# A change to a kernel

A Trainium2 kernel in raw Bass. Each change is traced through the code before it is run; then its result is given, and at the end why.

## The inputs

From the reference program:

~~~python
kernel_name = 'mk_gnn_resnorm_d4_gnn_r8_45e8c2'
~~~

The reference program's inputs, by name, type and shape:

~~~text
x: float32 [6250, 128]
src: int32 [206250]
dst: int32 [206250]
edge_type_8: int32 [206250]
edge_weight1: float32 [206250, 1]
node_vec1: float32 [6250, 1]
L0_gnn_W1: float32 [128, 128]
L0_gnn_b1: float32 [128]
L0_gnn_W2: float32 [128, 128]
L0_gnn_b2: float32 [128]
L0_gnn_eps: float32 [1]
L0_gnn_gamma: float32 [128]
L0_gnn_beta: float32 [128]
L1_gnn_bn0_gamma: float32 [128]
L1_gnn_bn0_beta: float32 [128]
L1_gnn_W1: float32 [128, 128]
L1_gnn_b1: float32 [128]
L1_gnn_bn1_gamma: float32 [128]
L1_gnn_bn1_beta: float32 [128]
L1_gnn_W2: float32 [128, 128]
L1_gnn_b2: float32 [128]
L1_gnn_bn2_gamma: float32 [128]
L1_gnn_bn2_beta: float32 [128]
L2_gnn_W1: float32 [8, 128, 128]
L2_gnn_root1: float32 [128, 128]
L2_gnn_b1: float32 [128]
L2_gnn_W2: float32 [8, 128, 128]
L2_gnn_root2: float32 [128, 128]
L2_gnn_b2: float32 [128]
L2_gnn_W3: float32 [8, 128, 128]
L2_gnn_root3: float32 [128, 128]
L2_gnn_b3: float32 [128]
L2_gnn_res_w: float32 [128, 128]
L2_gnn_res_b: float32 [128]
L3_gnn_W_lin: float32 [128, 128]
L3_gnn_a: float32 [256]
L3_gnn_gamma: float32 [128]
L3_gnn_beta: float32 [128]
~~~

## The kernel

This version passes the check below. Parts that the changes do not touch are left out, as marked.

~~~python
import concourse.bass as bass
from concourse import mybir
from contextlib import ExitStack
F32 = mybir.dt.float32
I32 = mybir.dt.int32
U32 = mybir.dt.uint32
ALU = mybir.AluOpType
ACT = mybir.ActivationFunctionType
AX = mybir.AxisListType
P = 128
N, E, D, REL = 6250, 206250, 128, 8
TILES = -(-N // P)
NPAD = TILES * P
LAST = N - (TILES - 1) * P
UNROLL = 16
HALF = UNROLL // 2
COLS = -(-E // (P * UNROLL)) * UNROLL
LASTCOLS = E - (P - 1) * COLS
CHUNKS = -(-(E // P + TILES) // UNROLL) * UNROLL
TURNS = CHUNKS // UNROLL
WIDE = CHUNKS * 4
ACCW = NPAD + P
PER = CHUNKS // P
PSLOTS = 2
ROW = D + 2
# ... lines 26 to 31 stand in the diff
class Stage(ExitStack):
    number = 0
    def __init__(self, nc):
        super().__init__()
        self.nc, self.own = nc, []
        Stage.number += 1
    def sem(self, name):
        self.own.append(self.nc.alloc_semaphore(f"{name}_{Stage.number}"))
        return self.own[-1]
    def sems(self, *names):
        return [self.sem(name) for name in names]
    def __exit__(self, *failure):
        super().__exit__(*failure)
        if self.own:
            self.nc.clear_and_free_semaphores(self.own)
            self.nc.all_engine_barrier()
class Memory:
    def __init__(self, nc, cs):
# ... lines 50 to 56 stand in the diff
        self.tile_of = sb("tile_of", [1, CHUNKS], I32)
        self.iota = sb("iota", [P, P])
        self.part = sb("part", [P, 1])
# ... lines 60 to 67 stand in the diff
        self.eps = self.small[:, 511:512]
        self.rows = sb("rows", [P, UNROLL, ROW])
        self.hot = sb("hot", [P, UNROLL, P])
        self.idx = sb("idx", [P, UNROLL], I32)
        self.recs = sb("recs", [P, UNROLL, 4])
        self.psum = [cs.enter_context(nc.psum_tensor(f"ps{i}", [P, 512], F32)) for i in range(8)]
        self.gathered = [cs.enter_context(nc.semaphore(f"gathered{u}")) for u in range(UNROLL)]
        self.gathered_to = 0
        self.written = [cs.enter_context(nc.semaphore(f"written{h}")) for h in range(2)]
        self.records = nc.dram_tensor("records", [CHUNKS * P + COLS, 4], F32, kind="Internal").ap()
        self.map = nc.dram_tensor("map", [CHUNKS], I32, kind="Internal").ap()
        self.edge_row = sb("edge_row", [P, CHUNKS], I32)
        self.edge_norm = sb("edge_norm", [P, CHUNKS])
        self.turned = sb("turned", [P, 2, P])
        self.kind = sb("kind", [P, PSLOTS, REL])
        self.count = sb("count", [P, (TILES + 1) * REL])
        self.dinv = sb("dinv", [P, TILES + 1])
        self.weights = sb("weights", [P, REL * D])
# ... lines 86 to 92 stand in the diff
        made = cs.sem("made")
        block = cs.enter_context(nc.Block())
        @block.gpsimd
        def _(pool):
            pool.iota(m.iota[:, :], [[1, P]], base=0, channel_multiplier=0, allow_small_or_imprecise_dtypes=True)
            pool.iota(m.part[:, :], [[0, 1]], base=0, channel_multiplier=1, allow_small_or_imprecise_dtypes=True)
            pool.memset(m.eps, LN_EPS)
            pool.memset(m.mean[:, :], 1.0 / D)
            pool.memset(m.ones[:, :], 1.0).then_inc(made, 1)
            pool.wait_ge(made, 1)
            pool.affine_select(out=m.ident[:, :], in_=m.ones[:, :], compare_op=ALU.is_equal, fill=0.0,
                               base=0, pattern=[[-1, P]], channel_multiplier=1)
            pool.affine_select(out=m.before[:, :], in_=m.ones[:, :], compare_op=ALU.is_gt, fill=0.0,
                               base=0, pattern=[[1, P]], channel_multiplier=-1)
def load_edges(nc, m, src, dst, etype, weight):
    raw = [m.big[0][:, k * COLS:(k + 1) * COLS] for k in range(4)]
    src_i, dst_i, type_i = (r.bitcast(I32) for r in raw[:3])
    rec = m.big[1][:, 0:4 * COLS].rearrange("p (c f) -> p c f", f=4)
    bin_f = m.big[2][:, 0:COLS]
    bin_i = m.big[3][:, 0:COLS].bitcast(I32)
    place_i = m.big[3][:, COLS:2 * COLS].bitcast(I32)
    with Stage(nc) as cs:
        blank, loaded, split, built, stored = cs.sems("blank", "loaded", "split", "built", "stored")
        block = cs.enter_context(nc.Block())
        @block.sync
        def _(sp):
            sp.wait_ge(blank, 4)
            for t, f in ((dst_i, dst), (src_i, src), (type_i, etype), (raw[3], weight)):
                for a, b in ((0, 112), (112, P - 1)):
                    sp.dma_start(t[a:b, :], f[a * COLS:b * COLS].rearrange("(p c) -> p c", c=COLS)).then_inc(loaded, 16)
                sp.dma_start(t[P - 1:P, 0:LASTCOLS],
                             f[(P - 1) * COLS:E].rearrange("(p c) -> p c", p=1)).then_inc(loaded, 16)
            sp.wait_ge(built, 2)
            sp.dma_start(m.records[0:CHUNKS * P, :].rearrange("(p c) f -> p (c f)", p=P), m.big[4][:, :]).then_inc(stored, 16)
            sp.wait_ge(stored, 16)
        @block.gpsimd
        def _(pool):
            empty = m.big[4][:, :].rearrange("p (c f) -> p c f", f=4)
            pool.memset(empty[:, :, :], 0.0).then_inc(built, 1)
            pool.wait_ge(built, 1)
            pool.memset(empty[:, :, 1], -1.0).then_inc(built, 1)
        @block.vector
        def _(dve):
# ... lines 136 to 138 left out
            dve.memset(raw[3][:, LASTCOLS:COLS], 0.0).then_inc(blank, 1)
            dve.wait_ge(loaded, 16 * 12)
# ... lines 141 to 148 left out
def sort_edges(nc, m):
# ... lines 150 to 153 left out
    slot = m.big[3][:, 0:COLS]
# ... lines 155 to 159 left out
    rec = m.big[1][:, 0:4 * COLS].rearrange("p (c f) -> p c f", f=4)
    total = m.small[:, 0:TILES]
    first = m.small[:, 64:64 + TILES]
# ... lines 163 to 171 left out
    with Stage(nc) as cs:
        made, counted, summed, step, mapped, map_out, map_in = cs.sems("made", "counted", "summed", "step", "mapped", "map_out", "map_in")
        block = cs.enter_context(nc.Block())
        @block.gpsimd
        def _(pool):
            pool.iota(bin_no, [[1, TILES]], base=0, channel_multiplier=0, allow_small_or_imprecise_dtypes=True).then_inc(made, 1)
            pool.iota(chunk_no, [[1, PER]], base=0, channel_multiplier=PER, allow_small_or_imprecise_dtypes=True).then_inc(made, 1)
            pool.iota(behind, [[1, COLS]], base=CHUNKS * P, channel_multiplier=0, allow_small_or_imprecise_dtypes=True).then_inc(made, 1)
            pool.memset(one, 1.0).then_inc(made, 1)
        @block.tensor
        def _(pe):
            pe.wait_ge(counted, TILES)
            pe.matmul(before_ps, m.before[:, :], total, start=True, stop=True).then_inc(summed, 1)
            pe.matmul(total_ps, m.ones[:, :], total, start=True, stop=True).then_inc(summed, 1)
        @block.vector
        def _(dve):
            steps = [0]
# ... lines 189 to 233 left out
        def _(sp):
            sp.wait_ge(mapped, 1)
            sp.dma_start(m.map.rearrange("(p c) -> p c", p=P), map_i).then_inc(map_out, 16)
            sp.wait_ge(map_out, 16)
            sp.dma_start(m.tile_of[0:1, :], m.map.rearrange("(p c) -> p c", p=1)).then_inc(map_in, 16)
            sp.wait_ge(map_in, 16)
    with Stage(nc) as cs:
        staged, begun = cs.sems("staged", "begun")
        written = m.written
        block = cs.enter_context(nc.Block())
        @block.scalar
        def _(act):
            def stage(i, h):
                act.copy(m.idx[:, h * HALF:(h + 1) * HALF], row_i[:, bass.ds(i * UNROLL + h * HALF, HALF)]).then_inc(staged, 1)
                act.copy(m.recs[:, h * HALF:(h + 1) * HALF, :], rec[:, bass.ds(i * UNROLL + h * HALF, HALF), :]).then_inc(staged, 1)
            stage(0, 0)
            stage(0, 1)
            with act.Fori(1, COLS // UNROLL) as i:
                for h in range(2):
                    act.wait_ge(written[h], 16 * HALF * i)
                    stage(i, h)
            for h in range(2):
                act.wait_ge(written[h], 16 * HALF * (COLS // UNROLL))
        @block.gpsimd
        def _(pool):
            with pool.Fori(0, COLS // UNROLL) as i:
                for h in range(2):
                    pool.wait_ge(staged, 4 * i + 2 * h + 2)
                    pool.sem_inc(begun, 1)
                    for u in range(h * HALF, (h + 1) * HALF):
                        pool.indirect_dma_start(m.records, bass.IndirectOffsetOnAxis(ap=m.idx[:, u:u + 1].bitcast(U32), axis=0),
                                                m.recs[:, u, :], None).then_inc(written[h], 16)
    with Stage(nc) as cs:
        back = cs.sem("back")
        block = cs.enter_context(nc.Block())
        rec = m.big[0][:, :].rearrange("p (c f) -> p c f", f=4)
        @block.sync
        def _(sp):
            sp.dma_start(m.big[0][:, :], m.records[0:CHUNKS * P, :].rearrange("(p c) f -> p (c f)", p=P)).then_inc(back, 16)
# ... lines 273 to 279 stand in the diff
            act.wait_ge(back, 16)
            act.copy(m.edge_type[:, :], rec[:, :, 2])
            act.copy(m.edge_w[:, :], rec[:, :, 3])
    with Stage(nc) as cs:
        done = cs.sem("done")
        block = cs.enter_context(nc.Block())
# ... lines 286 to 292 stand in the diff
            dve.tensor_copy(m.edge_row[:, :], row_f)
def gather_sum(nc, m, table, rows_of, acc, weight=None, scale_rows=None, count=False, norm=False):
    with Stage(nc) as cs:
        staged, begun, ready, product, added = cs.sems("staged", "begun", "ready", "product", "added")
        scaled, counted, typed, turned, copied, looked, found, mine = cs.sems("scaled", "counted", "typed", "turned", "copied", "looked", "found", "mine")
        gathered, before = m.gathered, m.gathered_to
        m.gathered_to += 16 * TURNS
        block = cs.enter_context(nc.Block())
        side = m.psum[4:4 + PSLOTS]
        turn_ps = m.psum[6:8]
        @block.scalar
        def _(act):
            with act.Fori(0, TURNS) as i:
                for u in range(UNROLL):
                    if u % HALF == 0:
                        act.wait_ge(product, i * UNROLL + u + HALF)
                        act.copy(m.idx[:, u:u + HALF], rows_of[:, bass.ds(i * UNROLL + u, HALF)]).then_inc(staged, 1)
                    if scale_rows is not None:
                        act.wait_ge(gathered[u], before + 16 * (i + 1))
                        act.activation(m.rows[:, u, 0:D], m.rows[:, u, 0:D], ACT.Copy,
                                       scale=scale_rows[:, bass.ds(i * UNROLL + u, 1)]).then_inc(scaled, 1)
                    if norm:
                        act.wait_ge(turned, i * UNROLL + u + 1)
                        act.wait_ge(looked, i * UNROLL + u + 1)
                        act.copy(m.turned[:, u % 2, :], turn_ps[u % 2][:, 0:P]).then_inc(copied, 1)
        @block.gpsimd
        def _(pool):
            with pool.Fori(0, TURNS) as i:
                for h in range(2):
                    pool.wait_ge(staged, 2 * i + h + 1)
                    pool.sem_inc(begun, 1)
                    for u in range(h * HALF, (h + 1) * HALF):
                        pool.indirect_dma_start(m.rows[:, u, 0:D], None, table,
                                                bass.IndirectOffsetOnAxis(ap=m.idx[:, u:u + 1].bitcast(U32), axis=0),
                                                ).then_inc(gathered[u], 16)
        @block.tensor
        def _(pe):
            pe.sem_inc(product, UNROLL)
            pe.sem_inc(added, PSLOTS)
            pe.sem_inc(counted, PSLOTS)
            pe.sem_inc(looked, 2)
            pe.sem_inc(found, PSLOTS)
            pe.sem_inc(copied, 2)
            with pe.Fori(0, TURNS) as i:
                if norm:
                    _, tiles = nc.values_load_multi_w_load_instructions(
                        m.tile_of[0:1, bass.ds(i * UNROLL, UNROLL)], engines=[pe.engine], min_val=0, max_val=TILES,
                        skip_runtime_bounds_check_because="a chunk's tile counts bins, of which there are TILES")
                def look_up(u):
                    pe.wait_ge(copied, 2 + i * UNROLL + u + 1)
                    pe.wait_ge(found, i * UNROLL + u + 1)
# ... lines 344 to 365 left out
        def _(dve):
            with dve.Fori(0, TURNS) as i:
                _, tiles = nc.values_load_multi_w_load_instructions(
                    m.tile_of[0:1, bass.ds(i * UNROLL, UNROLL)], engines=[dve.engine], min_val=0, max_val=TILES,
                    skip_runtime_bounds_check_because="a chunk's tile counts bins, of which there are TILES")
                def add(u):
# ... lines 372 to 376 left out
                    if count:
                        dve.wait_ge(mine, i * UNROLL + u + 1)
                        dve.wait_ge(counted, PSLOTS + i * UNROLL + u)
                        at = m.count[:, bass.ds(tiles[u] * REL, REL)]
# ... lines 381 to 383 left out
                    at = acc[:, bass.ds(tiles[u] * P, P)]
# ... lines 385 to 403 left out
def linear(nc, m, w, x, out, func=ACT.Identity, bias=0.0, times=None):
    with Stage(nc) as cs:
        product, taken = cs.sems("product", "taken")
        block = cs.enter_context(nc.Block())
        @block.tensor
        def _(pe):
            pe.sem_inc(taken, 2)
            with pe.Fori(0, BLKS // 2) as j:
                for k in range(2):
                    pe.wait_ge(taken, 2 * j + k + 1)
                    pe.matmul(m.psum[k][:, 0:BLK], w, x[:, bass.ds((2 * j + k) * BLK, BLK)],
                              start=True, stop=True).then_inc(product, 1)
        @block.scalar
        def _(act):
            with act.Fori(0, BLKS // 2) as j:
                for k in range(2):
                    act.wait_ge(product, 2 * j + k + 1)
                    act.activation(out[:, bass.ds((2 * j + k) * BLK, BLK)], m.psum[k][:, 0:BLK], func,
                                   bias=bias).then_inc(taken, 1)
        if times is not None:
            @block.vector
            def _(dve):
                with dve.Fori(0, BLKS // 2) as j:
                    for k in range(2):
                        dve.wait_ge(taken, 2 * j + k + 3)
                        at = out[:, bass.ds((2 * j + k) * BLK, BLK)]
                        dve.tensor_tensor(at, at, times[:, bass.ds((2 * j + k) * BLK, BLK)], ALU.mult)
SETS = 4
def write_table(nc, m, x, width, stage, store, scale=None):
    step = min(width, 512)
    banks = width // step
    with Stage(nc) as cs:
        held, product, taken = cs.sems("held", "product", "taken")
        stored = [cs.sem(f"stored{k}") for k in range(SETS)]
        block = cs.enter_context(nc.Block())
        turns = TILES // SETS
        assert turns * SETS + 1 == TILES
        @block.vector
        def _(dve):
            def tile(j, k):
                dve.wait_ge(product, (j * SETS + k + 1) * banks)
                dve.tensor_copy(m.hot[:, k, :], x[:, bass.ds((j * SETS + k) * P, P)]).then_inc(held, 1)
            dve.sem_inc(product, SETS * banks)
            with dve.Fori(0, turns) as j:
                for k in range(SETS):
                    tile(j, k)
            tile(turns, 0)
# ... lines 451 to 490 left out
def batch_norm(nc, m, x, out, gamma, beta, func=ACT.Identity):
# ... lines 492 to 495 left out
    mv, std, rstd, scale, shift = (m.bnc[:, 6 * parts + o:6 * parts + o + n] for o, n in ((0, 2), (2, 1), (3, 1), (4, 1), (5, 1)))
    with Stage(nc) as cs:
        step, rooted, ready = cs.sems("step", "rooted", "ready")
        block = cs.enter_context(nc.Block())
# ... lines 500 to 514 left out
        def _(act):
            act.wait_ge(step, parts + 1)
            act.activation(std, mv[:, 1:2], ACT.Sqrt, bias=m.eps).then_inc(rooted, 1)
            act.wait_ge(ready, 1)
            act.activation(out[:, 0:NPAD], x[:, 0:NPAD], func, bias=shift, scale=scale)
def combine(nc, m, parts):
    with Stage(nc) as cs:
        step = cs.sem("step")
        block = cs.enter_context(nc.Block())
        @block.vector
        def _(dve):
            for n, (out, in0, scalar, in1, op0, op1) in enumerate(parts):
                if n:
                    dve.wait_ge(step, n)
                dve.scalar_tensor_tensor(out, in0, scalar, in1, op0, op1).then_inc(step, 1)
def layer_norm(nc, m, x, out, tmp):
    with Stage(nc) as cs:
        mean, centred, squared, var, rooted, inverse, done = cs.sems("mean", "centred", "squared", "var", "rooted", "inverse", "done")
        block = cs.enter_context(nc.Block())
        sq = [tmp[:, k * BLK:(k + 1) * BLK] for k in range(2)]
        std = [tmp[:, (2 + k) * BLK:(3 + k) * BLK] for k in range(2)]
        at = lambda a, j, k: a[:, bass.ds((2 * j + k) * BLK, BLK)]
# ... lines 537 to 571 left out
def turn_tiles(nc, m, source, target):
    with Stage(nc) as cs:
        held, turned, taken = cs.sems("held", "turned", "taken")
        block = cs.enter_context(nc.Block())
# ... lines 576 to 578 left out
        def _(dve):
            dve.sem_inc(turned, group)
            with dve.Fori(0, group) as j:
                for k in range(group):
                    dve.wait_ge(turned, j * group + k + 1)
                    dve.tensor_copy(m.hot[:, k, :], source[:, bass.ds((j * group + k) * P, P)]).then_inc(held, 1)
        @block.tensor
        def _(pe):
            pe.sem_inc(taken, group)
            with pe.Fori(0, group) as j:
                for k in range(group):
                    pe.wait_ge(held, j * group + k + 1)
                    pe.wait_ge(taken, j * group + k + 1)
                    pe.transpose(m.psum[k][:, 0:P], m.hot[:, k, :], m.ident[:, :]).then_inc(turned, 1)
        @block.scalar
        def _(act):
            with act.Fori(0, group) as j:
                for k in range(group):
                    act.wait_ge(turned, group + j * group + k + 1)
                    act.copy(target[:, bass.ds((j * group + k) * P, P)], m.psum[k][:, 0:P]).then_inc(taken, 1)
def load_vectors(nc, m, a):
    with Stage(nc) as cs:
        clear, loaded, done = cs.sems("clear", "loaded", "done")
        block = cs.enter_context(nc.Block())
# ... lines 603 to 606 left out
        def _(dve):
            dve.memset(x_rows[:, full, :], 0.0).then_inc(clear, 1)
            dve.wait_ge(loaded, 16 * (len(VECTORS) + 1))
            dve.tensor_scalar(m.one_eps, m.one_eps, 1.0, None, ALU.add)
        @block.sync
        def _(sp):
            with nc.allow_non_contiguous_dma("a word to a partition"):
                for n, name in enumerate(VECTORS):
                    sp.dma_start(m.par[:, n:n + 1], a[name].rearrange("(p o) -> p o", o=1)).then_inc(loaded, 16)
                sp.dma_start(m.one_eps, a["L0_gnn_eps"].rearrange("(p o) -> p o", o=1).to_broadcast([P, 1])).then_inc(loaded, 16)
            sp.dma_start(x_rows[:, 0:full, :], a["x"][0:full * P, :].rearrange("(t p) d -> p t d", p=P)).then_inc(done, 16)
            sp.wait_ge(clear, 1)
            sp.dma_start(x_rows[0:LAST, full, :], a["x"][full * P:N, :]).then_inc(done, 16)
            sp.wait_ge(done, 32)
def load(nc, m, pairs, zero=()):
    with Stage(nc) as cs:
        loaded = cs.sem("loaded")
        block = cs.enter_context(nc.Block())
        @block.sync
        def _(sp):
            for out, in_ in pairs:
                sp.dma_start(out, in_).then_inc(loaded, 16)
            if pairs:
                sp.wait_ge(loaded, 16 * len(pairs))
        if zero:
            @block.vector
            def _(dve):
                for z in zero:
                    dve.memset(z, 0.0)
def degrees(nc, m, wide):
    with Stage(nc) as cs:
        step, rooted, spread, product, taken = cs.sems("step", "rooted", "spread", "product", "taken")
        block = cs.enter_context(nc.Block())
# ... lines 640 to 658 left out
        def _(act):
            act.wait_ge(step, 1)
            act.activation(m.dinv[:, :], m.dinv[:, :], ACT.Sqrt, bias=1.0).then_inc(rooted, 1)
            with act.Fori(0, group) as j:
                for k in range(group):
                    act.wait_ge(product, group + j * group + k + 1)
                    act.copy(wide[:, bass.ds((j * group + k) * P, P)], m.psum[k][:, 0:P]).then_inc(taken, 1)
        @block.tensor
        def _(pe):
            pe.sem_inc(taken, group)
            with pe.Fori(0, group) as j:
                for k in range(group):
                    pe.wait_ge(spread, j * group + k + 1)
                    pe.wait_ge(taken, j * group + k + 1)
                    pe.matmul(m.psum[k][:, 0:P], m.ones[:, :], m.hot[:, k, :], start=True, stop=True).then_inc(product, 1)
def attention_table(nc, m, x, stage, target_score):
    turns = TILES // SETS
    a_source, a_target = m.weights[:, 2 * D:3 * D], m.weights[:, 3 * D:4 * D]
    with Stage(nc) as cs:
        held, product, taken, scored = cs.sems("held", "product", "taken", "scored")
        stored = [cs.sem(f"stored{k}") for k in range(SETS)]
        block = cs.enter_context(nc.Block())
        @block.vector
        def _(dve):
            def hold(j, k):
                dve.wait_ge(product, j * SETS + k + 1)
                dve.tensor_copy(m.hot[:, k, :], x[:, bass.ds((j * SETS + k) * P, P)]).then_inc(held, 1)
            def score(j, k):
                dve.wait_ge(taken, SETS + j * SETS + k + 1)
                dve.scalar_tensor_tensor(m.hot[:, SETS + k, :], stage(k)[:, 0:D], 1.0, a_source, ALU.mult, ALU.mult,
                                         accum_out=stage(k)[:, D:D + 1]).then_inc(scored, 1)
                dve.scalar_tensor_tensor(m.hot[:, 2 * SETS + k, :], stage(k)[:, 0:D], 1.0, a_target, ALU.mult, ALU.mult,
                                         accum_out=target_score[:, bass.ds(j * SETS + k, 1)]).then_inc(scored, 1)
            dve.sem_inc(product, SETS)
            with dve.Fori(0, turns) as j:
# ... lines 694 to 697 left out
                dve.wait_ge(scored, 2 * SETS * (j + 1))
# ... lines 699 to 701 left out
        def _(pe):
            def tile(j, k):
                pe.wait_ge(held, j * SETS + k + 1)
                pe.wait_ge(taken, j * SETS + k + 1)
                pe.matmul(m.psum[k][:, 0:D], m.hot[:, k, :], m.weights[:, D:2 * D], start=True, stop=True).then_inc(product, 1)
            pe.sem_inc(taken, SETS)
# ... lines 708 to 711 left out
        @block.scalar
        def _(act):
            def tile(j, k):
                act.wait_ge(product, SETS + j * SETS + k + 1)
                act.copy(stage(k)[:, 0:D], m.psum[k][:, 0:D]).then_inc(taken, 1)
            for k in range(SETS):
                tile(0, k)
            with act.Fori(1, turns) as j:
                for k in range(SETS):
                    act.wait_ge(stored[k], 16 * j)
                    tile(j, k)
            act.wait_ge(stored[0], 16 * turns)
            tile(turns, 0)
        @block.sync
        def _(sp):
            def tile(j, k):
                sp.wait_ge(scored, 2 * (j * SETS + k + 1))
                sp.dma_start(m.att_table[bass.ds((j * SETS + k) * P, P), :], stage(k)).then_inc(stored[k], 16)
            with sp.Fori(0, turns) as j:
                for k in range(SETS):
                    tile(j, k)
            tile(turns, 0)
# ... lines 734 to 916 stand in the diff
        @block.tensor
        def _(pe):
            pe.transpose(m.psum[0][:, 0:D], W[:, 0:D], m.ident[:, :]).then_inc(turned, 1)
        @block.scalar
        def _(act):
            act.wait_ge(turned, 1)
# ... lines 923 to 943 stand in the diff
    shape = [P, TILES, D]
    view = lambda b: b.rearrange("p (t d) -> p t d", d=D)
    sums = acc[:, 0:TILES * ROW].rearrange("p (t r) -> p t r", r=ROW)
    x, y, tmp = view(x), view(y), view(tmp)
    z, mean, var = (m.small[:, 128 + 64 * n:128 + 64 * n + TILES] for n in range(3))
    gamma, beta = m.weights[:, 4 * D:5 * D], m.weights[:, 5 * D:6 * D]
    per_node = lambda v: v.unsqueeze(2).to_broadcast(shape)
    per_feature = lambda v: v.unsqueeze(1).to_broadcast(shape)
    with Stage(nc) as cs:
        step, asked, rooted, stored = cs.sems("step", "asked", "rooted", "stored")
        block = cs.enter_context(nc.Block())
        @block.vector
        def _(dve):
            steps = [0]
            def then(ins):
                steps[0] += 1
                ins.then_inc(step, 1)
                dve.wait_ge(step, steps[0])
            def norm(turn):
                then(dve.tensor_reduce(mean, y, AX.X, ALU.add))
                then(dve.tensor_scalar(mean, mean, 1.0 / D, None, ALU.mult))
                then(dve.tensor_tensor(y, y, per_node(mean), ALU.subtract))
                then(dve.tensor_tensor(tmp, y, y, ALU.mult))
                then(dve.tensor_reduce(var, tmp, AX.X, ALU.add))
                dve.tensor_scalar(var, var, 1.0 / D, None, ALU.mult).then_inc(asked, 1)
                dve.wait_ge(rooted, turn)
# ... lines 970 to 980 left out
            dve.tensor_tensor(y, y, per_node(var), ALU.mult).then_inc(asked, 1)
        @block.scalar
        def _(act):
            for turn in (1, 2):
                act.wait_ge(asked, turn)
                act.activation(var, var, ACT.Sqrt, bias=m.eps).then_inc(rooted, 1)
        @block.sync
        def _(sp):
            full = TILES - 1
            sp.wait_ge(asked, 3)
            sp.dma_start(out[0:full * P, :].rearrange("(t p) d -> p t d", p=P), y[:, 0:full, :]).then_inc(stored, 16)
            sp.dma_start(out[full * P:N, :], y[0:LAST, full, :]).then_inc(stored, 16)
            sp.wait_ge(stored, 32)
# ... lines 994 to 996 left out
def build(nc, a, out):
    with ExitStack() as cs:
        m = Memory(nc, cs)
        vec = {name: m.par[:, n:n + 1] for n, name in enumerate(VECTORS)}
        B = [b[:, 0:NPAD] for b in m.big]
# ... lines 1002 to 1008 left out
        load(nc, m, [(W[:, 0:D], a["L0_gnn_W1"]), (W[:, D:2 * D], a["L0_gnn_W2"]),
                     (B[4][:, 0:N], a["node_vec1"].rearrange("n o -> o n").to_broadcast([P, N]))],
             zero=[acc_whole, m.count[:, :], B[4][:, N:NPAD]])
# ... lines 1012 to 1052 left out
        block = cs.enter_context(nc.Block())
        @block.scalar
        def _(act):
            act.activation(out, x, ACT.Relu, bias=bias)
# ... lines 1057 to 1071 left out
~~~

## The check

Each version is built for the chip and then run in the instruction-level simulator with its race detector on. The run must end, and the outputs must be finite and agree with the reference within bounds. A version can fail by a data race, a semaphore race, a deadlock, NaN or inf, wrong values, a read of memory that it has not written, or a refusal by the build. The simulator fills memory that was never written with NaN and refuses most reads of bytes that still belong to an earlier tile. The race detector takes semaphore waits and drains, with what follows from them, as order. Queue order serves between TensorE's matmuls and transposes, except in the row-tile case below; on another engine it does not order a compute instruction's write after an earlier compute instruction's read, whatever the distance. It also counts as data races, when nothing orders them, two engines on one PSUM bank and 32-partition quadrant, reads included; two matmuls from different row tiles of one tiling mode into one bank and quadrant; and two Pool instructions in which different Q7 cores both read or both write the same 16 partitions, the cores being counted from each operand's start partition. A wait on an engine's compute instruction covers its earlier compute instructions. Most reads of SBUF or PSUM bytes last written under another tensor's name are refused, padding included.

## Change 1, to the kernel above

~~~diff
--- before.py
+++ after.py
@@ -26,6 +26,7 @@
 LN_EPS = 1e-5
 LEAK = 0.2
 LOW = -3.0e38
+FLOOR = -1.0e30
 BLK = 448
 BLKS = NPAD // BLK
 assert BLKS * BLK == NPAD and BLKS % 2 == 0
@@ -50,7 +51,7 @@
         def sb(name, shape, dt=F32):
             return cs.enter_context(nc.sbuf_tensor(name, shape, dt))
         self.big = [sb(f"big{i}", [P, WIDE]) for i in range(5)]
-        self.edge_src = sb("edge_src", [P, CHUNKS], I32)
+        self.edge_src = sb("edge_src", [P, CHUNKS + HALF], I32)
         self.edge_dst = sb("edge_dst", [P, CHUNKS])
         self.edge_type = sb("edge_type", [P, CHUNKS])
         self.edge_w = sb("edge_w", [P, CHUNKS])
@@ -60,8 +61,7 @@
         self.ident = sb("ident", [P, P])
         self.before = sb("before", [P, P])
         self.ones = sb("ones", [P, P])
-        self.shifted = sb("shifted", [P, 2, P])
-        self.seen = sb("seen", [P, HALF, 2])
+        self.target_score = sb("target_score", [P, TILES + 1])[:, :]
         self.mean = sb("mean", [P, P])
         self.small = sb("small", [P, 512])
         self.one_eps = self.small[:, 510:511]
@@ -86,7 +86,6 @@
         self.par = sb("par", [P, 24])
         self.bnc = sb("bnc", [P, 25 * 6 + 8])
         self.att_table = nc.dram_tensor("att_table", [NPAD, ROW], F32, kind="Internal").ap()
-        self.att_rows = nc.dram_tensor("att_rows", [2 * TURNS, P, HALF * ROW], F32, kind="Internal").ap()
         self.table = nc.dram_tensor("table", [REL * NPAD, D], F32, kind="Internal").ap()
 def make_constants(nc, m):
     with Stage(nc) as cs:
@@ -273,7 +272,8 @@
         @block.vector
         def _(dve):
             dve.wait_ge(back, 16)
-            dve.tensor_copy(m.edge_src[:, :], rec[:, :, 0].bitcast(I32))
+            dve.memset(m.edge_src[:, CHUNKS:], 0)
+            dve.tensor_copy(m.edge_src[:, 0:CHUNKS], rec[:, :, 0].bitcast(I32))
             dve.tensor_copy(m.edge_dst[:, :], rec[:, :, 1])
         @block.scalar
         def _(act):
@@ -286,7 +286,7 @@
         src_f, row_f = m.big[1][:, 0:CHUNKS], m.big[1][:, CHUNKS:2 * CHUNKS]
         @block.vector
         def _(dve):
-            dve.tensor_copy(src_f, m.edge_src[:, :]).then_inc(done, 1)
+            dve.tensor_copy(src_f, m.edge_src[:, 0:CHUNKS]).then_inc(done, 1)
             dve.wait_ge(done, 1)
             dve.scalar_tensor_tensor(row_f, m.edge_type[:, :], float(NPAD), src_f, ALU.mult, ALU.add).then_inc(done, 1)
             dve.wait_ge(done, 2)
@@ -734,183 +734,160 @@
             sp.wait_ge(stored[0], 16 * (turns + 1))
             for k in range(1, SETS):
                 sp.wait_ge(stored[k], 16 * turns)
-def gather_max(nc, m, top):
-    with Stage(nc) as cs:
-        staged, begun, ready, shifted, turned, found, top_of = cs.sems(
-            "staged", "begun", "ready", "shifted", "turned", "found", "top_of")
-        kept = [cs.sem(f"kept{h}") for h in range(2)]
+def wait(engine, sem, count):
+    if not isinstance(count, int) or count > 0:
+        engine.wait_ge(sem, count)
+def attend(nc, m, acc, neg_target, neg_max):
+    QUARTER = UNROLL // 4
+    with Stage(nc) as cs:
+        (staged, begun, marked, lifted, turned, summed, scored, lowest, new_max, grown, kept, powered, shrunk, back, weights,
+         product, added) = cs.sems("staged", "begun", "marked", "lifted", "turned", "summed", "scored", "lowest", "new_max", "grown",
+                                   "kept", "powered", "shrunk", "back", "weights", "product", "added")
         gathered, before = m.gathered, m.gathered_to
         m.gathered_to += 16 * TURNS
         block = cs.enter_context(nc.Block())
-        turn_ps = m.psum[0:2]
-        @block.scalar
-        def _(act):
-            def stage(i, h):
-                act.copy(m.idx[:, h * HALF:(h + 1) * HALF], m.edge_src[:, bass.ds(i * UNROLL + h * HALF, HALF)]).then_inc(staged, 1)
-            def shift(i, u):
-                act.wait_ge(ready, i * UNROLL + u + 1)
-                act.wait_ge(gathered[u], before + 16 * (i + 1))
-                act.wait_ge(turned, i * UNROLL + u + 1)
-                act.activation(m.shifted[:, u % 2, :], m.hot[:, u, :], ACT.Identity, bias=m.rows[:, u, D:D + 1]).then_inc(shifted, 1)
-            stage(0, 0)
-            stage(0, 1)
-            with act.Fori(0, TURNS - 1) as i:
-                for h in range(2):
-                    for u in range(h * HALF, (h + 1) * HALF):
-                        shift(i, u)
-                    act.wait_ge(kept[h], 16 * (i + 1))
-                    act.wait_ge(shifted, i * UNROLL + (h + 1) * HALF)
-                    stage(i + 1, h)
+        mark = m.hot[:, 0:2, :]
+        lift = m.hot[:, 2:4, :]
+        score = m.hot[:, 4:6, :]
+        power = m.hot[:, 6:8, :]
+        weight = m.hot[:, 8:10, :]
+        both = m.hot[:, 10:12, :]
+        turn_ps, back_ps, sums = m.psum[0:2], m.psum[2:4], m.psum[4:6]
+        low = m.small[:, 480:482]
+        neg = m.small[:, 482:484]
+        drop = m.small[:, 484:486]
+        factor = m.small[:, 486:490]
+        def tiles_of(engine, first, n):
+            _, tiles = nc.values_load_multi_w_load_instructions(
+                m.tile_of[0:1, bass.ds(first, n)], engines=[engine.engine], min_val=0, max_val=TILES,
+                skip_runtime_bounds_check_because="a chunk's tile counts bins, of which there are TILES")
+            return tiles
+        def turns(engine, lags, steps, needs_tiles):
+            deepest = max(lags)
+            tiles = tiles_of(engine, 0, UNROLL) if needs_tiles else None
             for u in range(UNROLL):
-                shift(TURNS - 1, u)
+                for lag in lags:
+                    if u >= lag:
+                        steps(0, u - lag, lag, tiles and tiles[u - lag])
+            with engine.Fori(1, TURNS) as i:
+                tiles = tiles_of(engine, i * UNROLL - deepest, UNROLL + deepest) if needs_tiles else None
+                for u in range(UNROLL):
+                    for lag in lags:
+                        steps(i, u - lag, lag, tiles and tiles[deepest + u - lag])
+            tiles = tiles_of(engine, TURNS * UNROLL - deepest, deepest) if needs_tiles and deepest else None
+            for u in range(deepest):
+                for lag in lags:
+                    if lag > u:
+                        steps(TURNS, u - lag, lag, tiles and tiles[deepest + u - lag])
         @block.gpsimd
         def _(pool):
             with pool.Fori(0, TURNS) as i:
-                for h in range(2):
-                    pool.wait_ge(staged, 2 * i + h + 1)
-                    pool.sem_inc(begun, 1)
-                    for u in range(h * HALF, (h + 1) * HALF):
-                        pool.indirect_dma_start(m.rows[:, u, :], None, m.att_table,
-                                                bass.IndirectOffsetOnAxis(ap=m.idx[:, u:u + 1].bitcast(U32), axis=0),
-                                                ).then_inc(gathered[u], 16)
-        @block.sync
-        def _(sp):
-            with sp.Fori(0, TURNS) as i:
-                for h in range(2):
-                    for u in range(h * HALF, (h + 1) * HALF):
-                        sp.wait_ge(gathered[u], before + 16 * (i + 1))
-                    sp.dma_start(m.att_rows[bass.ds(i * 2 + h, 1), :, :].rearrange("o p f -> (o p) f"),
-                                 m.rows[:, h * HALF:(h + 1) * HALF, :].rearrange("p u f -> p (u f)")).then_inc(kept[h], 16)
-            for h in range(2):
-                sp.wait_ge(kept[h], 16 * TURNS)
+                for u in range(UNROLL):
+                    if u % QUARTER == 0:
+                        pool.wait_ge(staged, 4 * i + u // QUARTER + 1)
+                        pool.sem_inc(begun, 1)
+                    pool.indirect_dma_start(m.rows[:, u, :], None, m.att_table,
+                                            bass.IndirectOffsetOnAxis(ap=m.idx[:, u:u + 1].bitcast(U32), axis=0),
+                                            ).then_inc(gathered[u], 16)
+        @block.scalar
+        def _(act):
+            def stage(turn, q):
+                at = bass.ds(turn * UNROLL + q * QUARTER, QUARTER)
+                act.copy(m.idx[:, q * QUARTER:(q + 1) * QUARTER], m.edge_src[:, at]).then_inc(staged, 1)
+            def steps(i, u, lag, tile):
+                c = i * UNROLL + u
+                if lag == 1:
+                    act.wait_ge(turned, c + 1)
+                    wait(act, scored, c - 1)
+                    act.activation(both[:, u % 2, :], turn_ps[u % 2][:, 0:P], ACT.Identity,
+                                   bias=m.target_score[:, bass.ds(tile, 1)]).then_inc(summed, 1)
+                elif lag == 3:
+                    act.wait_ge(back, c + 1)
+                    wait(act, product, c - 1)
+                    act.copy(weight[:, u % 2, :], back_ps[u % 2][:, 0:P]).then_inc(weights, 1)
+                elif lag == 0:
+                    slot = u % UNROLL
+                    act.wait_ge(marked, c + 1)
+                    act.wait_ge(gathered[slot], before + 16 * (i + 1))
+                    wait(act, turned, c - 1)
+                    act.activation(lift[:, u % 2, :], mark[:, u % 2, :], ACT.Identity,
+                                   bias=m.rows[:, slot, D:D + 1]).then_inc(lifted, 1)
+                    if u % QUARTER == 0:
+                        q = (u // QUARTER + 2) % 4
+                        if q < 2:
+                            ahead = i + 1
+                        else:
+                            ahead = i
+                        if not isinstance(ahead, int) or ahead > 0:
+                            act.wait_ge(product, (ahead - 1) * UNROLL + (q + 1) * QUARTER)
+                            stage(ahead, q)
+                else:
+                    act.wait_ge(kept, c + 1)
+                    wait(act, back, c - 1)
+                    act.activation(power[:, u % 2, :], score[:, u % 2, :], ACT.Exp, bias=neg[:, u % 2:u % 2 + 1]).then_inc(powered, 1)
+                    wait(act, added, c - 3)
+                    act.activation(factor[:, u % 4:u % 4 + 1], drop[:, u % 2:u % 2 + 1], ACT.Exp).then_inc(shrunk, 1)
+            for q in range(4):
+                stage(0, q)
+            turns(act, (1, 0, 3, 2), steps, True)
         @block.tensor
         def _(pe):
-            pe.sem_inc(turned, 2)
-            pe.sem_inc(found, 2)
-            with pe.Fori(0, TURNS) as i:
-                for u in range(UNROLL):
-                    pe.wait_ge(shifted, i * UNROLL + u + 1)
-                    pe.wait_ge(found, i * UNROLL + u + 1)
-                    pe.transpose(turn_ps[u % 2][:, 0:P], m.shifted[:, u % 2, :], m.ident[:, :]).then_inc(turned, 1)
-        @block.vector
-        def _(dve):
-            dve.sem_inc(top_of, 1)
-            with dve.Fori(0, TURNS) as i:
-                _, tiles = nc.values_load_multi_w_load_instructions(
-                    m.tile_of[0:1, bass.ds(i * UNROLL, UNROLL)], engines=[dve.engine], min_val=0, max_val=TILES,
-                    skip_runtime_bounds_check_because="a chunk's tile counts bins, of which there are TILES")
-                def reduce(u):
-                    dve.wait_ge(turned, 2 + i * UNROLL + u + 1)
-                    dve.tensor_reduce(m.seen[:, u % HALF, 0:1], turn_ps[u % 2][:, 0:P], AX.X, ALU.max).then_inc(found, 1)
-                    dve.wait_ge(found, 2 + i * UNROLL + u + 1)
-                    dve.wait_ge(top_of, i * UNROLL + u + 1)
-                    at = top[:, bass.ds(tiles[u], 1)]
-                    dve.tensor_tensor(at, at, m.seen[:, u % HALF, 0:1], ALU.max).then_inc(top_of, 1)
-                for u in range(UNROLL):
-                    dve.tensor_scalar(m.hot[:, u, :], m.iota[:, :], m.edge_dst[:, bass.ds(i * UNROLL + u, 1)], LOW,
-                                      ALU.not_equal, ALU.mult).then_inc(ready, 1)
-                    if u >= 2:
-                        reduce(u - 2)
-                reduce(UNROLL - 2)
-                reduce(UNROLL - 1)
-def attend(nc, m, acc):
-    with Stage(nc) as cs:
-        ready, turned, copied, looked, seen, raw, powered, weighted, product, added, step = cs.sems(
-            "ready", "turned", "copied", "looked", "seen", "raw", "powered", "weighted", "product", "added", "step")
-        loaded = [cs.sem(f"loaded{h}") for h in range(2)]
-        block = cs.enter_context(nc.Block())
-        turn_ps, side, sums = m.psum[0:2], m.psum[2:4], m.psum[4:6]
-        power = m.small[:, 480:480 + UNROLL]
-        leaky = m.small[:, 496:496 + HALF]
-        def tiles_of(engine, i):
-            _, tiles = nc.values_load_multi_w_load_instructions(
-                m.tile_of[0:1, bass.ds(i * UNROLL, UNROLL)], engines=[engine.engine], min_val=0, max_val=TILES,
-                skip_runtime_bounds_check_because="a chunk's tile counts bins, of which there are TILES")
-            return tiles
-        @block.sync
-        def _(sp):
-            with sp.Fori(0, TURNS) as i:
-                for h in range(2):
-                    sp.wait_ge(product, i * UNROLL + (h + 1) * HALF)
-                    sp.dma_start(m.rows[:, h * HALF:(h + 1) * HALF, :].rearrange("p u f -> p (u f)"),
-                                 m.att_rows[bass.ds(i * 2 + h, 1), :, :].rearrange("o p f -> (o p) f")).then_inc(loaded[h], 16)
-        @block.tensor
-        def _(pe):
-            pe.sem_inc(product, UNROLL)
-            pe.sem_inc(added, 2)
-            pe.sem_inc(copied, 2)
-            pe.sem_inc(seen, 2)
-            pe.sem_inc(looked, 2)
-            with pe.Fori(0, TURNS) as i:
-                tiles = tiles_of(pe, i)
-                for h in range(2):
-                    for u in range(h * HALF, (h + 1) * HALF):
-                        c = i * UNROLL + u
-                        pe.wait_ge(ready, c + 1)
-                        pe.wait_ge(copied, c + 1)
-                        pe.transpose(turn_ps[u % 2][:, 0:P], m.hot[:, u, :], m.ident[:, :]).then_inc(turned, 1)
-                        pe.wait_ge(copied, c + 3)
-                        pe.wait_ge(seen, c + 1)
-                        pe.matmul(side[u % 2][:, 0:2], m.turned[:, u % 2, :], m.count[:, bass.ds(tiles[u] * REL, 2)],
-                                  start=True, stop=True).then_inc(looked, 1)
-                    for u in range(h * HALF, (h + 1) * HALF):
-                        c = i * UNROLL + u
-                        pe.wait_ge(weighted, c + 1)
-                        pe.wait_ge(added, c + 1)
-                        pe.matmul(sums[u % 2][:, 0:ROW], m.hot[:, u, :], m.rows[:, u, :], start=True, stop=True).then_inc(product, 1)
-        @block.scalar
-        def _(act):
-            with act.Fori(0, TURNS) as i:
-                for h in range(2):
-                    for u in range(h * HALF, (h + 1) * HALF):
-                        c = i * UNROLL + u
-                        act.wait_ge(turned, c + 1)
-                        act.wait_ge(looked, c + 1)
-                        act.copy(m.turned[:, u % 2, :], turn_ps[u % 2][:, 0:P]).then_inc(copied, 1)
-                    act.wait_ge(raw, 2 * i + h + 1)
-                    act.activation(power[:, h * HALF:(h + 1) * HALF], leaky, ACT.Exp).then_inc(powered, 1)
-        @block.vector
-        def _(dve):
-            with dve.Fori(0, TURNS) as i:
-                tiles = tiles_of(dve, i)
-                for h in range(2):
-                    for u in range(h * HALF, (h + 1) * HALF):
-                        c = i * UNROLL + u
-                        dve.wait_ge(product, c + 1)
-                        dve.tensor_scalar(m.hot[:, u, :], m.iota[:, :], m.edge_dst[:, bass.ds(c, 1)], None,
-                                          ALU.is_equal).then_inc(ready, 1)
-                        if u % HALF:
-                            dve.wait_ge(looked, 2 + c)
-                            dve.tensor_copy(m.seen[:, u % HALF - 1, :], side[(u - 1) % 2][:, 0:2]).then_inc(seen, 1)
-                    last = i * UNROLL + (h + 1) * HALF
-                    dve.wait_ge(looked, 2 + last)
-                    dve.tensor_copy(m.seen[:, HALF - 1, :], side[1][:, 0:2]).then_inc(seen, 1)
-                    dve.wait_ge(seen, 2 + last)
-                    dve.wait_ge(loaded[h], 16 * (i + 1))
-                    n = 2 * (2 * i + h)
-                    score = m.rows[:, h * HALF:(h + 1) * HALF, D]
-                    dve.tensor_tensor(leaky, score, m.seen[:, :, 1], ALU.add).then_inc(step, 1)
-                    dve.wait_ge(step, n + 1)
-                    dve.scalar_tensor_tensor(leaky, leaky, LEAK, leaky, ALU.mult, ALU.max).then_inc(step, 1)
-                    dve.wait_ge(step, n + 2)
-                    dve.tensor_tensor(leaky, leaky, m.seen[:, :, 0], ALU.subtract).then_inc(raw, 1)
-                    dve.wait_ge(powered, 2 * i + h + 1)
-                    for u in range(h * HALF, (h + 1) * HALF):
-                        dve.tensor_scalar(m.hot[:, u, :], m.hot[:, u, :], power[:, u:u + 1], None, ALU.mult).then_inc(weighted, 1)
-                    for u in range(h * HALF, (h + 1) * HALF):
-                        c = i * UNROLL + u
-                        dve.wait_ge(product, UNROLL + c + 1)
-                        dve.wait_ge(added, 2 + c)
-                        at = acc[:, bass.ds(tiles[u] * ROW, ROW)]
-                        dve.tensor_tensor(at, at, sums[u % 2][:, 0:ROW], ALU.add).then_inc(added, 1)
+            def steps(i, u, lag, tile):
+                c = i * UNROLL + u
+                if lag == 0:
+                    pe.wait_ge(lifted, c + 1)
+                    wait(pe, summed, c - 1)
+                    pe.transpose(turn_ps[u % 2][:, 0:P], lift[:, u % 2, :], m.ident[:, :]).then_inc(turned, 1)
+                elif lag == 2:
+                    pe.wait_ge(powered, c + 1)
+                    wait(pe, weights, c - 1)
+                    pe.transpose(back_ps[u % 2][:, 0:P], power[:, u % 2, :], m.ident[:, :]).then_inc(back, 1)
+                else:
+                    pe.wait_ge(weights, c + 1)
+                    wait(pe, added, c - 1)
+                    pe.matmul(sums[u % 2][:, 0:ROW], weight[:, u % 2, :], m.rows[:, u % UNROLL, :],
+                              start=True, stop=True).then_inc(product, 1)
+            turns(pe, (0, 2, 3), steps, False)
+        @block.vector
+        def _(dve):
+            def steps(i, u, lag, tile):
+                c = i * UNROLL + u
+                if lag == 0:
+                    wait(dve, lifted, c - 1)
+                    dve.tensor_scalar(mark[:, u % 2, :], m.iota[:, :], m.edge_dst[:, bass.ds(c, 1)], LOW,
+                                      ALU.not_equal, ALU.mult).then_inc(marked, 1)
+                elif lag == 4:
+                    dve.wait_ge(product, c + 1)
+                    dve.wait_ge(shrunk, c + 1)
+                    wait(dve, added, c)
+                    at = acc[:, bass.ds(tile * ROW, ROW)]
+                    dve.scalar_tensor_tensor(at, at, factor[:, u % 4:u % 4 + 1], sums[u % 2][:, 0:ROW],
+                                             ALU.mult, ALU.add).then_inc(added, 1)
+                else:
+                    at = neg_max[:, bass.ds(tile, 1)]
+                    dve.wait_ge(summed, c + 1)
+                    wait(dve, powered, c - 1)
+                    dve.scalar_tensor_tensor(score[:, u % 2, :], both[:, u % 2, :], LEAK, both[:, u % 2, :],
+                                             ALU.mult, ALU.max).then_inc(scored, 1)
+                    dve.wait_ge(scored, c + 1)
+                    dve.tensor_reduce(low[:, u % 2:u % 2 + 1], score[:, u % 2, :], AX.X, ALU.max, negate=True).then_inc(lowest, 1)
+                    wait(dve, shrunk, c - 1)
+                    wait(dve, kept, c)
+                    dve.wait_ge(lowest, c + 1)
+                    dve.tensor_tensor(neg[:, u % 2:u % 2 + 1], low[:, u % 2:u % 2 + 1], at, ALU.min).then_inc(new_max, 1)
+                    dve.wait_ge(new_max, c + 1)
+                    dve.tensor_tensor(drop[:, u % 2:u % 2 + 1], neg[:, u % 2:u % 2 + 1], at, ALU.subtract).then_inc(grown, 1)
+                    dve.wait_ge(grown, c + 1)
+                    dve.tensor_copy(at, neg[:, u % 2:u % 2 + 1]).then_inc(kept, 1)
+            turns(dve, (0, 4, 1), steps, True)
 def attention(nc, m, a, out):
     B = [b[:, 0:NPAD] for b in m.big]
     W = m.weights
     spread = lambda f, n: f.rearrange("(o d) -> o d", o=1).to_broadcast([P, n])
-    target_score, top = m.small[:, 0:TILES + 1], m.small[:, 64:64 + TILES + 1]
+    target_score, neg_max = m.target_score, m.small[:, 64:64 + TILES + 1]
     load(nc, m, [(W[:, 0:D], a["L3_gnn_W_lin"]), (W[:, 2 * D:4 * D], spread(a["L3_gnn_a"], 2 * D)),
                  (W[:, 4 * D:5 * D], spread(a["L3_gnn_gamma"], D)), (W[:, 5 * D:6 * D], spread(a["L3_gnn_beta"], D))],
-         zero=[m.big[1][:, 0:(TILES + 1) * ROW], m.count[:, :], target_score])
+         zero=[m.big[1][:, 0:(TILES + 1) * ROW], target_score])
     with Stage(nc) as cs:
         turned = cs.sem("turned")
         block = cs.enter_context(nc.Block())
@@ -923,21 +900,10 @@
             act.copy(W[:, D:2 * D], m.psum[0][:, 0:D])
         @block.vector
         def _(dve):
-            dve.memset(top, LOW)
+            dve.memset(neg_max, -FLOOR)
             dve.memset(m.rows[:, 0:SETS, D + 1:D + 2], 1.0)
     attention_table(nc, m, B[0], lambda k: m.rows[:, k, :], target_score)
-    gather_max(nc, m, top)
-    with Stage(nc) as cs:
-        step = cs.sem("step")
-        block = cs.enter_context(nc.Block())
-        pair = m.count[:, :].rearrange("p (t r) -> p t r", r=REL)
-        @block.vector
-        def _(dve):
-            dve.tensor_copy(pair[:, :, 1], target_score)
-            dve.tensor_tensor(top, top, target_score, ALU.add).then_inc(step, 1)
-            dve.wait_ge(step, 1)
-            dve.scalar_tensor_tensor(pair[:, :, 0], top, LEAK, top, ALU.mult, ALU.max)
-    attend(nc, m, m.big[1])
+    attend(nc, m, m.big[1], target_score, neg_max)
     turn_tiles(nc, m, B[0], B[3])
     finish(nc, m, m.big[1], B[3], B[2], B[4], out)
 def finish(nc, m, acc, x, y, tmp, out):
~~~

### Trace

1. Hunks in order.
- `FLOOR` is new, so `-FLOOR` = 1e30.
- `edge_src` widens to `CHUNKS + HALF` columns.
- `shifted`, `seen` and `att_rows` go, and `target_score` becomes its own tensor, [128, 50].
- The tail of `edge_src` gets a memset, and the copies use `0:CHUNKS`.
- `gather_max` and the old `attend` become one `attend` with 17 semaphores, `m.hot` slots 0 to 11, PSUM banks 0 to 5 and `m.small` 480:490.
- `neg_max` is `m.small[:, 64:114]`, and `m.count` leaves the zero list.

2. Constants. TILES = 49, E // P = 1611, CHUNKS = 1664, TURNS = 104, QUARTER = 4. The removed blocks take only their own Stage's waits with them. `gathered_to` still rises once, and the new gathers add 16·104 per slot.

3. Is the `edge_src` tail large enough? At i = 103, u = 8 gives q = 0, ahead = 104, columns 1664:1668. u = 12 gives columns 1668:1672. The width is 1672, and the memset writes 1664:1672 under that name, disjoint from the copy. The last `steps(TURNS, ...)` calls need `lag > u`, so lag 0 never runs there. The bounds hold.

4. Does `staged` match the Pool waits? The four `stage(0, q)` calls give 1 to 4. In turn 0, u = 0 and 4 have ahead = 0 and skip, while u = 8 and 12 give 5 and 6. Turn 1, u = 0 stages (1, q2) as 7. Pool waits `4*i + q + 1`, so (1, q2) needs 7. The counts agree.

5. Can `m.idx` or `m.rows` be overwritten early? Staging (ahead, q) waits `product >= (ahead-1)*16 + (q+1)*4`. For (1, q0) that is 4, the matmul of chunk 3. That matmul follows `weights`, `back`, `powered`, `kept`, `summed`, `turned` and `lifted`, and each lift waited on `gathered[slot]`. So the gathers and both readers of slots 0 to 3 are complete. At i = 1, u = 0 the wait is 12 with c = 16, five chunks behind. The last two stagings wait 1652 and 1656, both reachable.

6. Deadlock? At step s ACT issues both(s-1), lift(s), weight(s-3), power and factor(s-2). PE issues turn(s), back(s-2), product(s-3). DVE issues mark(s), add(s-4), score chain(s-1).
- both(s-1) needs turn(s-1), which needs lift(s-1) from step s-1.
- lift(s) needs mark(s), which needs lift(s-2).
- power(s-2) needs `kept` of s-2, from DVE step s-1.
- factor(s-2) waits `added >= s-5`, the add of chunk s-6.
- score(s-1) waits on power(s-3), from ACT step s-1.
- product(s-3) needs weight(s-3), in ACT step s ahead of power(s-2), and the add of s-5.
- back(s-2) stands before product(s-3) on PE and needs power(s-2), whose waits point to earlier steps.

Gathers for chunk 16 need staging 5, issued at step 8. Every edge points back or to a step position that does not wait in return, so no cycle forms.

7. Buffer reuse, slot c % 2, with chunk c-2 as the former user.
- `mark`: `wait(dve, lifted, c - 1)`.
- `lift`: `wait(act, turned, c - 1)`.
- `turn_ps`: `wait(pe, summed, c - 1)`.
- `both`: `wait(act, scored, c - 1)`.
- `score`: the ACT reader is covered by `powered >= c-1`. The DVE reduce of c-2 is covered by the earlier `dve.wait_ge(lowest, c + 1)`.
- `low`, `neg`, `drop`: `new_max`, `kept >= c`, `powered` and `shrunk >= c-1` cover the readers.
- `power`, `back_ps`, `weight`, `sums`: `back`, `weights`, `product` and `added`, each at c-1.
- `factor[c % 4]`: `added >= c-3` is the add of chunk c-4.
- `at` in `neg_max`: the copy waits `grown`, and the next min waits `kept >= c`.

ACT's read of `drop` follows `kept >= c+1`, which covers the earlier DVE subtract. Banks 0 to 3 alternate between PE and ACT, and banks 4 and 5 between PE and DVE, each under these waits. Python's `%` maps u = -1 to slot 15 and parity 1, which matches chunk 16i-1. Each semaphore has one engine as its incrementer, or one DMA in flight.

8. Tile indices. In the loop, `tiles_of` loads from `i*16 - deepest`, and index `deepest + u - lag` is chunk 16i+u-lag. For DVE at i = 103 the load spans 1644:1664. The tail loads 1660:1664. Both lie inside `tile_of`. Tile 49 reaches column 49 of `target_score` and `neg_max`, and byte range 49·130 to 6500 columns of `acc`, all initialised. The loads now hold 19 values on ACT and 20 on DVE against 16 before. The Trainium skill does not say how many registers an engine has, so no refusal follows from the printed lines.

9. Operands. The bias `m.target_score[:, bass.ds(tile, 1)]` is an SBUF pointer at a register offset, which an activation accepts as a per-partition operand. The add reads one PSUM tensor only. The matmul output of 130 fp32 columns fits one bank. Identity, Copy and Exp need no arithmetic on PSUM by Pool. `negate=True` is new, and the builder's lines for it are left out.

10. Values on a live lane. `mark` is 0 on a match and -3e38 elsewhere. Adding the source and target scores leaves -3e38, finite. The leaky step gives max(-6e37, -3e38) = -6e37. `neg = min(low, at)` is minus the running maximum. `drop = neg - at` is old maximum minus new, so `factor` rescales `acc` per node partition. `power` is [node, edge], turned back to [edge, node], and the matmul gives [node, 130] with column 129 as the sum of weights. The algebra is the online softmax.

11. Can NaN or inf arise on empty lanes? With no edge for a node, `low` = 6e37 and `neg` = 1e30. The exponent is -6e37 + 1e30, so `power` = 0. `drop` = 0 and `factor` = 1. On a first edge `drop` is about -1e30, so `factor` = 0 multiplies a zeroed `acc`. Padding records carry destination -1 and source 0, so they gather row 0 with weight 0. All 130 columns of `att_table` are stored from `stage(k)`, with column 129 set to 1.0. A node with no edges keeps a zero sum, as under the old one-hot; the division lies in lines left out.

12. `m.count` is no longer read by `attend`, so dropping its zeroing changes nothing printed. `target_score` is zeroed by `load` before `attention_table` writes columns 0 to 48. `attention` passes `target_score` as `neg_target`, which is unused.

13. Weighing. No race, cycle, unwritten read or non-finite value follows from the printed lines. The open points are the larger register loads and `negate=True`, both possible build refusals that the printed lines do not show. The riskiest new access is the gather rewriting `m.rows[:, u, :]` behind the matmul, closed by `act.wait_ge(product, (ahead - 1) * UNROLL + (q + 1) * QUARTER)`. The forecast is a pass.

Verdict before the run: it passes the check (chance of passing: 66 in 100).

### Result

The version passed the check.

## Why change 1 passed

A near version failed with a data race:

~~~text
RaceCondition: Single-core race (core 0)
WRITE(small) without proper synchronization with prior op READ(small) which is DVE instruction #26050, but this WRITE is only synchronized with DVE instructions through #26049.
Prior Instruction I-10815 : DVE TensorTensor wait:S[new_max_63]>=1 out=[dt.float32@small_set+484:[[512, 128], [1, 1]]] in=[dt.float32@small_set+482:[[512, 128], [1, 1]], dt.float32@small_set:R[DVE_tmp_10812][[512, 128], [1, 1]]] op=AluOpType.subtract  update:S[grown_63]++1
Current Instruction I-10816 : DVE TensorCopy out=[dt.float32@small_set:R[DVE_tmp_10812][[512, 128], [1, 1]]] in=[dt.float32@small_set+482:[[512, 128], [1, 1]]]  update:S[kept_63]++1
~~~

From that version to this one:

~~~diff
--- before.py
+++ after.py
@@ -878,4 +878,5 @@
                     dve.wait_ge(new_max, c + 1)
                     dve.tensor_tensor(drop[:, u % 2:u % 2 + 1], neg[:, u % 2:u % 2 + 1], at, ALU.subtract).then_inc(grown, 1)
+                    dve.wait_ge(grown, c + 1)
                     dve.tensor_copy(at, neg[:, u % 2:u % 2 + 1]).then_inc(kept, 1)
             turns(dve, (0, 4, 1), steps, True)
~~~

The tightest place is the update of the running maximum in `attend`. With `at = neg_max[:, bass.ds(tile, 1)]`, the subtract `dve.tensor_tensor(drop[...], neg[...], at, ALU.subtract).then_inc(grown, 1)` reads the old value, and the next VectorE instruction, `dve.tensor_copy(at, neg[:, u % 2:u % 2 + 1])`, overwrites it.

The rule comes from the check: outside TensorE, queue order does not order a compute instruction's write after an earlier compute instruction's read, whatever the distance. `dve.wait_ge(grown, c + 1)` supplies that order.

The near version lacked this line, and its message names the pair. I-10815 is the subtract: it writes `small_set+484` (`drop`, slot 0) and reads `small_set+482` (`neg`) and `R[DVE_tmp_10812]` (`at`). I-10816 is the copy, writing the same register-addressed column with no wait. `new_max>=1` marks chunk 0. The copy was ordered only through #26049, the min behind `new_max`, while the read was #26050.

ScalarE's read of `drop` for `factor` did not need this line: the check takes `kept >= c + 1` as covering the earlier subtract.

Whether the unwaited pair would corrupt `drop` on a chip was not run. The Trainium skill, in VectorE: DVE Perf Modes, reports stale data for a same-engine read after a write and does not speak of this direction.

The trace in hindsight. Step 7 decided it: "the copy waits `grown`" is the line the near version lacked.

The counts of steps 5 and 6 hold. Step 9 gave no source for the register-offset bias, but it is not false: `gather_sum` already passes `scale=scale_rows[:, bass.ds(i * UNROLL + u, 1)]`, and this version built. Step 8 has two slips. Its "byte range" is a range of columns, 6370 to 6500. Its "16 before" holds for VectorE only, since the printed lines show no earlier tile load on ScalarE. Step 13 ranked the gather as the riskiest access, while the near version failed at the copy into `at`.

The pass settles the 19- and 20-value tile loads, `negate=True` and that bias in the build. Step 11's division rested on left-out lines.

To carry over. When a change adds an in-place running value on VectorE, where one instruction reads the old value and the next overwrites it, check that a wait that covers that reader, or an explicit drain, stands before the overwrite; the check does not take queue order for it.
